# A change to a kernel

A Trainium2 kernel in raw Bass. Each change is traced through the code before it is run; then its result is given, and at the end why.

## The inputs

The reference program's inputs, by name, type and shape:

~~~text
L0_attn_x: float32 [8, 256, 128]
L0_attn_W_w: float32 [3072, 128]
L0_attn_W_b: float32 [3072]
L0_attn_out_w: float32 [128, 1024]
L0_attn_out_b: float32 [128]
L0_ffn_weight: float32 [128, 128]
L1_attn_in_proj_w: float32 [4, 512, 128]
L1_attn_conv_w: float32 [4, 256, 1, 4]
L1_attn_conv_b: float32 [4, 256]
L1_attn_x_proj_w: float32 [4, 40, 256]
L1_attn_dt_proj_w: float32 [4, 256, 8]
L1_attn_dt_proj_b: float32 [4, 256]
L1_attn_A_log: float32 [4, 256, 16]
L1_attn_D_skip: float32 [4, 256]
L1_attn_out_proj_w: float32 [4, 128, 256]
L1_attn_ln_w: float32 [4, 128]
L1_attn_ln_b: float32 [4, 128]
L1_attn_fnorm_w: float32 [128]
L1_attn_fnorm_b: float32 [128]
L1_ffn_router_w: float32 [16, 128]
L1_ffn_router_bias: float32 [16]
L1_ffn_up_proj: float32 [16, 128, 64]
L1_ffn_gate_proj: float32 [16, 128, 64]
L1_ffn_down_proj: float32 [16, 64, 128]
L1_ffn_sh_gate: float32 [128, 128]
L1_ffn_sh_up: float32 [128, 128]
L1_ffn_sh_down: float32 [128, 128]
L2_attn_wq_lin: float32 [128, 128]
L2_attn_bq_lin: float32 [128]
L2_attn_wk_lin: float32 [128, 128]
L2_attn_bk_lin: float32 [128]
L2_attn_wv_lin: float32 [128, 128]
L2_attn_bv_lin: float32 [128]
L2_attn_wq_loc: float32 [128, 128]
L2_attn_bq_loc: float32 [128]
L2_attn_wk_loc: float32 [128, 128]
L2_attn_bk_loc: float32 [128]
L2_attn_wv_loc: float32 [128, 128]
L2_attn_bv_loc: float32 [128]
L2_attn_wo: float32 [128, 128]
L2_attn_bo: float32 [128]
L2_attn_wg1: float32 [384, 128]
L2_attn_bg1: float32 [128]
L2_attn_wg2: float32 [128, 128]
L2_attn_bg2: float32 [128]
L2_attn_rel_bias: float32 [129, 16]
L2_attn_ln_g: float32 [128]
L2_attn_ln_b: float32 [128]
L2_ffn_router_w: float32 [128, 16]
L2_ffn_router_b: float32 [16]
L2_ffn_w1: float32 [16, 128, 256]
L2_ffn_b1: float32 [16, 256]
L2_ffn_w2: float32 [16, 256, 128]
L2_ffn_b2: float32 [16, 128]
L3_attn_Wqg: float32 [128, 1280]
L3_attn_Wkv: float32 [128, 1280]
L3_attn_Wout: float32 [1024, 128]
L3_ffn_qweights: int32 [6, 128, 128]
L3_ffn_scales: float32 [6, 128, 8]
L3_ffn_biases: float32 [6, 128]
L3_ffn_lora_a: float32 [6, 32, 128]
L3_ffn_lora_b: float32 [6, 128, 32]
L3_ffn_ln_gamma: float32 [3, 128]
L3_ffn_ln_beta: float32 [3, 128]
~~~

## The kernel

This version passes the check below. Parts that the changes do not touch are left out, as marked.

~~~python
from contextlib import ExitStack
import numpy as np
import concourse.bass as bass
from concourse import mybir
F32 = mybir.dt.float32
BF16 = mybir.dt.bfloat16
I32 = mybir.dt.int32
U32 = mybir.dt.uint32
ALU = mybir.AluOpType
ACT = mybir.ActivationFunctionType
AX_X = mybir.AxisListType.X
P = 128
B, S = 8, 256
TS = S // P
W = TS * P
# ... lines 16 to 51 left out
    K.live_sems = []
# ... lines 53 to 73 left out
def norm_vector(K, N, dve, link, src, n, before=None):
# ... lines 75 to 85 left out
def norm_stats(N, dve, src):
    for j in range(TS):
        i = dve.bn_stats(N.bn[:, j, :], src(j)).then_inc(N.own, 1)
# ... lines 89 to 110 left out
def stage_signed_ffn(K, tag):
    nc = K.nc
    with ExitStack() as scope:
        K.scope = scope
# ... lines 115 to 122 left out
        (sums, stats, eps_in, rstd, neg_ready, sgn_ready, xn_ready, xt_ps, xnt_ready, prod, done) = make_sems(
# ... lines 124 to 127 left out
        with nc.Block() as block:
            K.start_loads(block, tag)
            @block.vector
            def _(dve):
                xs = lambda s, j: K.x[:, s * W + j * P:s * W + (j + 1) * P]
                for n in range(B + 4):
# ... lines 134 to 162 left out
                    if 0 <= s < B:
                        dve.wait_ge(prod, s + 1)
                        x = K.x[:, s * W:(s + 1) * W]
                        dve.scalar_tensor_tensor(x, K.ps[2 + s % 2][:, 0:W], 0.5, x, ALU.mult, ALU.add).then_inc(done, 1)
                    if ahead and n == 8:
                        dve.wait_ge(done, 2)
# ... lines 169 to 183 left out
            def _(act):
                for s in range(B):
# ... lines 186 to 188 left out
                    act.activation(xnt[:, s % 2, :], K.ps[s % 2][:, 0:W], ACT.Copy).then_inc(xnt_ready, 1)
# ... lines 190 to 192 left out
            def _(pe):
                for n in range(B + 1):
# ... lines 195 to 203 left out
                    if s >= 0:
# ... lines 205 to 207 left out
                        if s >= 2:
                            pe.wait_ge(done, s - 1)
# ... lines 210 to 229 left out
def stage_softmax_attention(K, tag):
    nc = K.nc
    H, DH = 16, 64
    G = H // 2
    with ExitStack() as scope:
        K.scope = scope
# ... lines 236 to 247 left out
        (link_s, xnt_ready, v_ps, v_ready, qk_ps, qk_ready, sc_ready, max_ready, exp_ready, normed,
         pt_ps, pt_ready, av_ps, ot_ready, y_ps, done) = make_sems(
# ... lines 250 to 252 left out
        wq, wk, wv, wo = (field(K, "a0", n) for n in ("wq", "wk", "wv", "wo"))
# ... lines 254 to 258 left out
        with nc.Block() as block:
            K.start_loads(block, tag)
            @block.vector
            def _(dve):
                for sem in (qk_ready, done):
# ... lines 264 to 277 left out
                def prepare(i, s, q):
                    xs = lambda j: K.x[:, bass.ds(s * W + j * P, P)]
                    if i == STATS:
                        link = chain(dve, link_s)
                        for j in range(TS):
                            k = dve.bn_stats(N.bn[:, j, :], xs(j))
                        link(k)
                        for j in range(TS):
                            k = dve.bn_aggr(N.mv[:, j, :], N.bn[:, j, :])
                        k.then_inc(N.stats, 1)
                    if i == APPLY:
                        dve.wait_ge(N.rstd, s + 1)
                        for j in range(TS):
                            k = dve.tensor_scalar(N.out[:, j * P:(j + 1) * P], xs(j), N.mv[:, j, 0:1],
                                                  N.rs[:, j:j + 1], ALU.subtract, ALU.mult)
                        k.then_inc(N.xn, 1)
                    if i == XT:
                        dve.wait_ge(N.xt, s + 1)
                        dve.tensor_copy(xnt[:, q, :], K.ps[7][:, 0:W]).then_inc(xnt_ready, 1)
                    if i == G - 1:
                        values(s, q, 0)
                def slot(i, now, last, nxt):
# ... lines 300 to 316 left out
                    if last and i == ADD:
# ... lines 318 to 325 left out
                        dve.tensor_tensor(xs, K.ps[7][:, 0:W], xs, ALU.add).then_inc(done, 1)
# ... lines 327 to 371 left out
            def _(pe):
# ... lines 373 to 387 left out
                def transposed_input(s, free):
                    pe.wait_ge(done, free)
# ... lines 390 to 497 left out
class Router:
    def __init__(self, K, stage, pack, topk, buffers, prev):
        self.topk, self.prev = topk, prev
        self.weights, self.bias, self.weights_in = field(K, pack, "rw"), field(K, pack, "rb"), K.loaded[pack]
# ... lines 502 to 515 left out
        self.scratch = K.nc.dram_tensor(f"{stage}_comb_rows", (E, WP), F32, kind="Internal").ap()
# ... lines 517 to 593 left out
    G = E // 2
# ... lines 595 to 597 left out
        K.scope = scope
        sb = K.sb
        R, ahead = K.router, K.ahead
# ... lines 601 to 767 left out
def stage_gelu_experts(K, tag):
    nc = K.nc
    NP = B // 2
    with ExitStack() as scope:
        K.scope = scope
        sb = K.sb
        R = K.router
# ... lines 775 to 786 left out
        with nc.Block() as block:
# ... lines 788 to 836 left out
            def _(act):
                act.wait_ge(K.loaded["m2"], 16)
                STEPS = {5: "xnt", 8: "exp", 10: "combt"}
                for p in range(NP + 1):
                    for e in range(E):
                        g = p * E + e
                        if p < NP:
                            for c in range(2):
# ... lines 845 to 847 left out
                                act.activation(gelu[:, g % 2, c, :], h_bank(g, c)[:, :], ACT.Gelu,
                                               bias=b1[:, 2 * e + c:2 * e + c + 1]).then_inc(gelu_ready, 1)
# ... lines 850 to 911 left out
        K.scope = scope
# ... lines 913 to 938 left out
def state_space_layers(K, tag, m):
# ... lines 940 to 949 left out
    scratch = nc.dram_tensor(f"{tag}_bc_rows", (2 * NS, S), F32, kind="Internal").ap()
    with ExitStack() as scope:
        K.scope = scope
        N = Norm(K, tag)
        (dve_s, act_s, dve_hold, xn_ready, xin_ps, z_ps, xc_ready, z_ready, bc_ps, rows_ready, rows_out, dt_ps,
         abs_ready, exp_ready, ln_ready, plus_ready, part_ready, relu_ready, dt_sum, bias_ready, mean_ready, dt_ready, dup_ready, dus_ready, da_ready, dbu_dve, dbu_pool,
         h_ready, hc_ready, sum_done, yg_ready, out_ps, done) = make_sems(
# ... lines 957 to 985 left out
        both = lambda a: a.unsqueeze(1).broadcast_to([P, 2, C, S])
# ... lines 987 to 990 left out
        with nc.Block() as block:
            K.start_loads(block, tag)
            @block.sync
            def _(sp):
                for u in range(L * B):
# ... lines 996 to 1001 left out
                    for k in range(4):
                        if u:
                            sp.wait_ge(hc_ready, u * NP - NP + 2 * k + 2)
                        src = scratch.rearrange("(k r) t -> k (r t)", k=4)[k:k + 1, :].broadcast_to([P, 8 * S])
                        sp.dma_start(spread[:, k, :, :], src).then_inc(loaded[k], 16)
            @block.vector
            def _(dve):
# ... lines 1009 to 1036 left out
                def prepare(i, nxt, after):
                    if after and i == 2:
                        l, s, q = after
                        a = s + l * B
                        xs = lambda t: xm[:, bass.ds(s * W + t * P, P)]
                        link = chain(dve, dve_s)
                        if nxt:
                            dve.wait_ge(bias_ready, a)
                        if l > 0:
                            dve.wait_ge(done, a - B + 3)
                        else:
                            dve.wait_ge(xm_ready, s + 1)
                        for t in range(TS):
                            k = dve.bn_stats(N.bn[:, t, :], xs(t))
                        link(k)
                        for t in range(TS):
                            k = dve.bn_aggr(N.mv[:, t, :], N.bn[:, t, :])
                        k.then_inc(N.stats, 1)
                    if nxt and i == 4:
                        l, s, q = nxt
                        b = s + l * B
                        dve.wait_ge(dt_sum, b + 1)
                        dve.wait_ge(relu_ready, b + 1)
                        dve.tensor_tensor(flat(dt[:, q, :, :]), K.ps[7][:, :], flat(vw[:, :, :]), ALU.add).then_inc(dt_ready, 1)
# ... lines 1061 to 1068 left out
                def slot(i, now, last, nxt, after):
# ... lines 1070 to 1091 left out
                    prepare(i, nxt, after)
                    if now and not nxt and i == 7:
                        dve.wait_ge(done, 2 + (L - 1) * B + 2)
# ... lines 1095 to 1097 left out
                def prepare_first(i, nxt, after):
                    prepare(i, nxt, after)
# ... lines 1100 to 1109 left out
            def _(pool):
# ... lines 1111 to 1115 left out
                def prepare(i, nxt, after):
                    if after and i == 3:
                        if nxt:
                            pool.wait_ge(N.xn, after[1] + after[0] * B)
                        a = after[1] + after[0] * B
                        pool.wait_ge(N.stats, a + 1)
                        pool.sem_inc(N.pool, 1)
                        pool.tensor_scalar(nb[:, :], N.mv[:, :, 0], -1.0, None, ALU.mult).then_inc(mean_ready, 1)
                        pool.tensor_scalar(N.rs[:, :], N.mv[:, :, 1], EPS, None, ALU.add).then_inc(N.pool, 1)
                        pool.wait_ge(N.pool, 2 * (a + 1))
                        pool.tensor_tensor(N.rs[:, :], N.rs[:, :], K.neg_half[:, 0:TS], ALU.pow).then_inc(N.rstd, 1)
                        pool.wait_ge(mean_ready, a + 1)
                        pool.wait_ge(N.rstd, a + 1)
                        pool.tensor_tensor(nb[:, :], nb[:, :], N.rs[:, :], ALU.mult).then_inc(bias_ready, 1)
                    if nxt and i == 5:
                        l, s, q = nxt
                        b = s + l * B
                        pool.wait_ge(dt_ready, b + 1)
                        pool.tensor_tensor(du[:, q, :, :], dt[:, q, :, :], xc[:, q, :, :], ALU.mult).then_inc(dus_ready, 1)
                def slot(i, now, last, nxt, after):
# ... lines 1136 to 1156 left out
                    prepare(i, nxt, after)
                    if not now and i == 0:
                        route_gpsimd(K, ahead, pool, 0)
                before_units(prepare)
                over_units(pool, slot, 1)
            @block.scalar
            def _(act):
                def prepare(i, nxt, after):
# ... lines 1165 to 1172 left out
                    if nxt and i == 1:
# ... lines 1174 to 1176 left out
                        act.activation(ve[:, :, :], va[:, :, :], ACT.Exp, scale=-1.0).then_inc(exp_ready, 1)
                    if nxt and i == 2:
                        act.wait_ge(exp_ready, b + 1)
                        act.activation(vu[:, :, :], ve[:, :, :], ACT.Identity, bias=K.ones[:, 0:1]).then_inc(plus_ready, 1)
                        act.wait_ge(plus_ready, b + 1)
                        act.activation(va[:, :, :], vu[:, :, :], ACT.Identity, bias=K.ones[:, 0:1],
                                       scale=-1.0).then_inc(part_ready, 1)
                        act.activation(flat(vw[:, :, :]), K.ps[7][:, :], ACT.Relu).then_inc(relu_ready, 1)
# ... lines 1185 to 1189 left out
                    if after and i == 4:
# ... lines 1191 to 1193 left out
                        for t in range(TS):
                            k = act.activation(N.out[:, t * P:(t + 1) * P], xm[:, bass.ds(s * W + t * P, P)], ACT.Identity,
                                               bias=nb[:, t:t + 1], scale=N.rs[:, t:t + 1])
                        k.then_inc(N.xn, 1)
                    if after and i == 5:
                        act.wait_ge(N.xt, a + 1)
                        act.activation(xpad[:, q, KC - 1:KC - 1 + S], K.ps[7][:, 0:S], ACT.Identity,
                                       bias=f(l, "lnb"), scale=f(l, "lnw")).then_inc(xn_ready, 1)
                    if after and i == 7:
                        act.wait_ge(xin_ps, a + 1)
                        for c in range(C):
                            k = act.activation(xc[:, q, c, :], K.ps[7][:, c * S:(c + 1) * S], ACT.Silu,
                                               bias=f(l, "cb")[:, c:c + 1])
# ... lines 1207 to 1211 left out
                def decays(l, u, q, j):
                    g = u * NP + j
                    act.wait_ge(h_ready, g + 1)
                    for n in range(2):
                        for c in range(C):
                            o = n * C * S + c * S
                            k = c * NS + 2 * j + n
                            i = act.activation(decay(j)[:, o + 1:o + S], dt[:, q, c, 1:S], ACT.Exp,
                                               scale=aneg[:, l, k:k + 1])
# ... lines 1221 to 1226 left out
                def slot(i, now, last, nxt, after):
# ... lines 1228 to 1236 left out
                    if last and i == 4:
# ... lines 1238 to 1240 left out
                        act.activation(res[:, bass.ds(s * W, W)], y_bank(q)[:, 0:W], ACT.Copy).then_inc(done, 1)
                    prepare(i, nxt, after)
                    if not now and i == 3:
                        route_scalar(K, ahead, act, 0, "xnt")
                act.sem_inc(done, 2)
# ... lines 1246 to 1249 left out
                before_units(prepare)
# ... lines 1251 to 1256 left out
            def _(pe):
                def prepare(i, nxt, after):
# ... lines 1259 to 1278 left out
                    if nxt and i == 5:
                        pe.wait_ge(done, b + 1)
# ... lines 1281 to 1302 left out
                def slot(i, now, last, nxt, after):
                    prepare(i, nxt, after)
# ... lines 1305 to 1322 left out
                    if last and i == 3:
                        l, s, q = last
                        pe.wait_ge(yg_ready, s + l * B + 1)
                        for t in range(TS):
                            pe.matmul(y_bank(q)[:, t * P:(t + 1) * P], K.ident[:, :],
                                      xm[:, bass.ds(s * W + t * P, P)], start=True, stop=False)
                            if l + 1 == L:
                                pe.matmul(y_bank(q)[:, t * P:(t + 1) * P], K.ident[:, :],
                                          K.x[:, bass.ds(s * W + t * P, P)], start=False, stop=False)
# ... lines 1332 to 1335 left out
                def prepare_all(i, nxt, after):
                    prepare(i, nxt, after)
# ... lines 1338 to 1342 left out
def stage_window_linear_attention(K, tag):
    nc = K.nc
    H, DH = 16, 8
    G = H // 4
# ... lines 1347 to 1352 left out
    CW = P + H
    SCALE = float(np.float32(1.0 / np.sqrt(DH)))
    with ExitStack() as scope:
        K.scope = scope
# ... lines 1357 to 1359 left out
        ht = sb(f"{tag}_ht", [P, 2, W])
        band = field(K, "a2", "band").rearrange("p (h j) -> p h j", h=H)
        compact = sb(f"{tag}_compact", [P, G, CW])
        bqs = sb(f"{tag}_bq_scaled", [P, 1])
        bgh = sb(f"{tag}_bg2_half", [P, 1])
# ... lines 1365 to 1384 left out
        osb = sb(f"{tag}_out_rows", [P, G, S])
# ... lines 1386 to 1388 left out
        g1 = sb(f"{tag}_gate1", [P, S])
        gate = sb(f"{tag}_gate", [P, S])
        diff = sb(f"{tag}_diff", [P, S])
        gd = sb(f"{tag}_gate_diff", [P, S])
        ot = sb(f"{tag}_out_t", [P, S])
        (dve_s, pool_s, dve_hold, pool_hold, blocks_made, va_clear, pr_clear, masked, ht_ready, ql_ps, qm_ready, qexp_ready, kv_ps, kv_ready, kmin_ready, kexp_ready,
         kl_ready, ql_ready, kvs_ps, kvs_ready, lin_ps, lin_ready, qk_ps, qk_ready, sc_ps, max_ready, exp_ready,
         pt_ps, pt_act, pt_dve, o_ps, o_ready, comp_ps, win_ready, lw_ps, lwt_ready, diff_ready, g1_ps, g1_ready, g2_ps,
         gate_ready, ot_ready, y_ps, x_ready, done) = make_sems(
            K, tag, "dve_chain pool_chain dve_hold pool_hold row_blocks v_window_cleared probs_cleared band_masked ht_ready ql_product qmin_ready qexp_ready kv_product "
# ... lines 1399 to 1401 left out
                    "diff_ready gate1_product gate1_ready gate2_product gate_ready mix_ready y_product x_ready seq_done")
        f = lambda n: field(K, "a2", n)
        at, _ = pack_offset("a2", "wkl")
        wkv = K.pack["a2"][:, at:at + 3 * P]
# ... lines 1406 to 1411 stand in the diff
            if h < 0:
                s, h = s - 1, h + H
            if isinstance(s, int) and s < 0:
                return
# ... lines 1416 to 1419 left out
        with nc.Block() as block:
            K.start_loads(block, tag)
            @block.vector
            def _(dve):
# ... lines 1424 to 1434 left out
                link(dve.tensor_scalar(bgh[:, :], f("bg2"), 0.5, None, ALU.mult))
                dve.sem_inc(blocks_made, 1)
                def statistics(L, src, link):
                    for j in range(TS):
                        k = dve.bn_stats(L.bn[:, j, :], src(j))
# ... lines 1440 to 1443 left out
                def prepare(i, s, q):
                    if i == 2:
                        xs = lambda j: K.x[:, bass.ds(s * W + j * P, P)]
                        statistics(N, xs, chain(dve, dve_s))
                        if not (isinstance(s, int) and s == 0):
                            dve.wait_ge(x_ready, s)
                        norm_apply(N, dve, xs, s)
                    if i == 4:
                        link = chain(dve, dve_s)
                        dve.wait_ge(N.xn, s + 1)
                        statistics(M, lambda j: N.out[:, j * P:(j + 1) * P], link)
                    if i == 10:
                        dve.wait_ge(ql_ps, s + 1)
                        dve.tensor_scalar(qexp[:, :], K.ps[7][:, 0:S], f("bql"), 0.0, ALU.add, ALU.min)
                        dve.tensor_scalar(qmax[:, :], K.ps[7][:, 0:S], f("bql"), 0.0, ALU.add, ALU.max).then_inc(qm_ready, 1)
                    if i in (11, 12):
                        j = i - 11
                        dve.wait_ge(kv_ps, s * 2 + j + 1)
                        dve.tensor_tensor(kvo[:, j, 0:2 * P], K.ps[7][:, 0:2 * P], bkv, ALU.add)
                        dve.tensor_tensor(va[:, q, j, :, 0:DH], K.ps[7][:, 2 * P:3 * P].rearrange("p (h d) -> p h d", h=H),
                                          f("bvc").rearrange("p (h d) -> p h d", h=H), ALU.add).then_inc(kv_ready, 1)
                    if i == 13:
                        dve.wait_ge(kv_ready, s * 2 + 2)
                        dve.tensor_scalar(kexp[:, :, :], kvo[:, :, 0:P], 0.0, None, ALU.min).then_inc(kmin_ready, 1)
                    if i == 15:
                        dve.wait_ge(kexp_ready, s + 1)
                        dve.scalar_tensor_tensor(kl[:, :, :], kvo[:, :, 0:P], 0.0, kexp[:, :, :], ALU.max, ALU.add)\
                           .then_inc(kl_ready, 1)
                def slot(i, now, last, nxt):
                    if now:
# ... lines 1474 to 1476 left out
                        dve.wait_ge(exp_ready, s * H + i + 1)
                        dve.sem_inc(dve_hold, 1)
                        for t in range(TS):
                            k = dve.tensor_tensor_reduce(
# ... lines 1481 to 1487 stand in the diff
                            link = chain(dve, dve_s)
                            lp = K.ps[7][:, 0:TS * LW].rearrange("p (t e) -> p t e", t=TS)
                            dve.wait_ge(lin_ps, s + 1)
                            link(dve.tensor_scalar(den[:, :], lp[:, :, P], 1e-6, None, ALU.add))
# ... lines 1492 to 1495 left out
                    if last and i == 5:
                        s, q = last
                        link = chain(dve, dve_s)
                        cp = K.ps[6][:, 0:TS * CW].rearrange("p (t e) -> p t e", t=TS)
                        dve.wait_ge(comp_ps, s + 1)
                        link(dve.reciprocal(winv[:, :, :], cp[:, :, P:CW]))
# ... lines 1502 to 1504 left out
                                                  winv[:, t, :].unsqueeze(2).broadcast_to([P, H, DH]), ALU.mult)
                        k.then_inc(win_ready, 1)
                    if last and i == 13:
                        s, q = last
# ... lines 1509 to 1515 stand in the diff
                    if at and at[2] in BY_DVE:
                        s, q, h = at
                        dve.wait_ge(o_ps, s * G + h // 4 + 1)
# ... lines 1519 to 1521 left out
                    if now and not nxt and i in AHEAD:
                        if i == 1:
                            dve.wait_ge(ahead.weights_in, 16)
                            dve.wait_ge(done, 2)
                        route_vector(K, ahead, dve, 0, AHEAD[i])
                for i in range(H):
                    if i == 11:
                        dve.wait_ge(va_clear, 1)
                    prepare(i, 0, 0)
# ... lines 1531 to 1535 left out
            def _(pool):
# ... lines 1537 to 1542 left out
                def prepare(i, s, q):
                    if i == 2:
                        norm_pool(K, N, pool, s)
                    if i == 4:
                        link = chain(pool, pool_s)
                        pool.wait_ge(M.stats, s + 1)
                        pool.sem_inc(pool_hold, 1)
                        link(pool.tensor_scalar(M.rs[:, :], M.mv[:, :, 1], EPS, None, ALU.add))
                        link(pool.tensor_tensor(M.rs[:, :], M.rs[:, :], K.neg_half[:, 0:TS], ALU.pow))
                        for j in range(TS):
                            k = pool.tensor_scalar(M.out[:, j * P:(j + 1) * P], N.out[:, j * P:(j + 1) * P],
                                                   M.mv[:, j, 0:1], M.rs[:, j:j + 1], ALU.subtract, ALU.mult)
                        k.then_inc(M.xn, 1)
                    if i == 8:
                        link = chain(pool, pool_s)
                        xs = K.x[:, bass.ds(s * W, W)]
                        pool.wait_ge(N.xn, s + 1)
                        pool.sem_inc(pool_hold, 1)
                        link(pool.tensor_tensor(xs, xs, N.out[:, :], ALU.add))
                        xs = xs.rearrange("p (t e) -> p t e", t=TS)
                        pool.tensor_tensor(xs, xs, f("bo").unsqueeze(1).broadcast_to([P, TS, P]), ALU.add).then_inc(x_ready, 1)
                    if i == 13:
                        pool.wait_ge(qexp_ready, s + 1)
                        if not (isinstance(s, int) and s == 0):
                            pool.wait_ge(lin_ps, s)
                        pool.tensor_tensor(ql[:, :], qmax[:, :], qexp[:, :], ALU.add).then_inc(ql_ready, 1)
                def slot(i, now, last, nxt):
# ... lines 1570 to 1573 left out
                    if last and i == 11:
                        s, q = last
                        link = chain(pool, pool_s)
                        pool.wait_ge(gate_ready, s + 1)
                        pool.sem_inc(pool_hold, 1)
                        link(pool.tensor_scalar(gd[:, :], gate[:, :], 1.0, 0.5, ALU.add, ALU.mult))
                        pool.wait_ge(diff_ready, s + 1)
                        link(pool.tensor_tensor(gd[:, :], gd[:, :], diff[:, :], ALU.mult))
                        pool.tensor_tensor(ot[:, :], gd[:, :], lwt[:, 1, :], ALU.add).then_inc(ot_ready, 1)
                    if nxt:
                        prepare(i, *nxt)
                    if now and not nxt and i == 3:
                        route_gpsimd(K, ahead, pool, 0)
                def constants():
# ... lines 1588 to 1590 left out
                    link(pool.memset(compact[:, :, :], 0.0))
                    for g in range(G):
                        rows = compact[:, g, 32 * g:32 * g + 32].rearrange("p (r d) -> p r d", r=4)
                        pool.affine_select(out=rows, in_=rows, compare_op=ALU.not_equal, fill=1.0, base=0,
                                           pattern=[[-32, 4], [-1, DH]], channel_multiplier=1)
                        sums = compact[:, g, P + 4 * g:P + 4 * g + 4]
# ... lines 1597 to 1604 left out
                for i in range(H):
                    prepare(i, 0, 0)
# ... lines 1607 to 1610 left out
            def _(act):
                act.wait_ge(K.loaded["a2"], 16)
                act.wait_ge(blocks_made, 2)
                def prepare(i, s, q):
                    if i == 8:
                        act.wait_ge(M.xt, s + 1)
                        act.activation(ht[:, q, :], K.ps[7][:, 0:W], ACT.Identity, bias=f("lnb"),
                                       scale=f("lng")).then_inc(ht_ready, 1)
                    if i == 11:
                        act.wait_ge(qm_ready, s + 1)
                        act.activation(qexp[:, :], qexp[:, :], ACT.Exp).then_inc(qexp_ready, 1)
                    if i == 14:
                        act.wait_ge(kmin_ready, s + 1)
                        act.activation(kexp[:, :, :], kexp[:, :, :], ACT.Exp).then_inc(kexp_ready, 1)
                        act.wait_ge(qk_ps, s + 1)
                        act.activation(qc[:, q, :], K.ps[7][:, 0:S], ACT.Identity, bias=bqs[:, :], scale=SCALE)
                    if i in (14, 15):
                        for g in ((0,), (1, 2, 3))[i - 14]:
                            act.activation(km[:, q, g, :], K.ps[7][:, S:2 * S], ACT.Identity, bias=bkm[:, g:g + 1],
                                           scale=rows_of[:, g:g + 1]).then_inc(qk_ready, 1)
                def slot(i, now, last, nxt):
                    at = lagged(i, 7, H, now, last)
                    if at and at[2] % 4 == 0:
                        s, q, h = at
                        act.wait_ge(o_ps, s * G + h // 4 + 3)
# ... lines 1636 to 1645 stand in the diff
                        act.wait_ge(pt_ps, s * H + i + 1)
                        for t in range(TS):
                            k = act.activation(pr[:, i % 4, t, KEY0[t]:KEY0[t] + KW], sc[:, i % 4, t, :], ACT.Exp,
                                               bias=mn[:, i, t:t + 1], scale=-1.0)
# ... lines 1650 to 1661 left out
                    if nxt:
                        prepare(i, *nxt)
# ... lines 1664 to 1669 left out
                for i in range(H):
                    prepare(i, 0, 0)
# ... lines 1672 to 1674 left out
            def _(pe):
# ... lines 1676 to 1678 left out
                def prepare(i, s, q):
                    hj = lambda j: ht[:, q, j * P:(j + 1) * P]
                    if i == 8:
                        norm_tensor(K, M, pe, s, K.ps[7])
                    if i == 10:
                        pe.wait_ge(ht_ready, s + 1)
                        pe.matmul(K.ps[7][:, 0:S], f("wql"), ht[:, q, :], start=True, stop=True).then_inc(ql_ps, 1)
                    if i == 11:
                        pe.wait_ge(qm_ready, s + 1)
                        pe.matmul(K.ps[7][:, 0:3 * P], hj(0), wkv, start=True, stop=True).then_inc(kv_ps, 1)
                    if i == 12:
                        pe.wait_ge(kv_ready, s * 2 + 1)
                        pe.matmul(K.ps[7][:, 0:3 * P], hj(1), wkv, start=True, stop=True).then_inc(kv_ps, 1)
                    if i == 14:
                        pe.wait_ge(kv_ready, s * 2 + 2)
                        pe.matmul(K.ps[7][:, 0:S], f("wqc"), ht[:, q, :], start=True, stop=True)
                        pe.matmul(K.ps[7][:, S:2 * S], f("wkc"), ht[:, q, :], start=True, stop=True).then_inc(qk_ps, 1)
                def slot(i, now, last, nxt):
                    if now:
                        s, q = now
                        g = i // 4
                        if i % 4 == 0:
# ... lines 1701 to 1703 left out
                            for t in range(TS):
                                for r in range(4):
                                    k = pe.matmul(K.ps[r][:, t * KW:(t + 1) * KW],
                                                  qc[32 * r:32 * r + 32, q, t * P:(t + 1) * P],
# ... lines 1708 to 1728 stand in the diff
                                pe.wait_ge(lwt_ready, last[0] + 1)
                        prepare(i, *nxt)
                    if now and not nxt and i == 8:
                        pe.wait_ge(ahead.weights_in, 16)
# ... lines 1733 to 1740 left out
                    if at:
                        s, q, h = at
                        pe.wait_ge(exp_ready, s * H + h + 5)
                        wait_copied(pe, s, h - 2)
                        for c in range(TS):
                            for t in range(TS):
# ... lines 1747 to 1752 stand in the diff
                        if now:
                            pe.wait_ge(lin_ready, now[0] + 1)
                        else:
                            pe.wait_ge(ahead.combt, 1)
                        for n, src in enumerate((lin[:, q, :, :], win[:, :, :])):
                            for t in range(TS):
                                k = pe.transpose(K.ps[7][:, n * S + t * P:n * S + (t + 1) * P], src[:, t, :], K.ident[:, :])
                        k.then_inc(lw_ps, 1)
                    at = lagged(i, 6, H, now, last)
                    if at and at[2] % 4 == 0:
                        s, q, h = at
                        g = h // 4
                        wait_copied(pe, s, max(n for n in BY_DVE if n < h + 4))
                        wait_copied(pe, s, max(n for n in BY_ACT if n < h + 4))
                        if g:
# ... lines 1768 to 1775 stand in the diff
                            for r in range(4):
                                k = pe.matmul(K.ps[6][32 * r:32 * r + 32, 0:S], va[:, q, c, h + r, :],
                                              pt[:, (h + r) % 8, c, :], start=(c == 0), stop=(c == TS - 1))
# ... lines 1779 to 1808 stand in the diff
                    prepare(i, 0, 0)
                over_sequences(pe, slot, H, TAIL)
def stage_quantised_ffn(K, tag):
    nc = K.nc
    NB, NP = 3, B // 2
    N = NB * NP
    with ExitStack() as scope:
        K.scope = scope
# ... lines 1817 to 1845 left out
        with nc.Block() as block:
            K.start_loads(block, tag)
            @block.vector
            def _(dve):
# ... lines 1850 to 1866 left out
                if first:
# ... lines 1868 to 1871 left out
                    link(dve.tensor_tensor(w[:, :], w[:, :], f("scale"), ALU.mult))
# ... lines 1873 to 1937 left out
            def _(act):
# ... lines 1939 to 1944 left out
                for m in range(N + 2):
                    n = m - 2
                    if 0 <= n < N:
# ... lines 1948 to 1950 left out
                        act.activation(gt[:, n % 2, :], yn[:, n % 2, :], ACT.Gelu, bias=f("bet")[:, n // NP:n // NP + 1],
                                       scale=f("gam")[:, n // NP:n // NP + 1]).then_inc(gt_ready, 1)
                    if m < N:
# ... lines 1954 to 1956 left out
                        act.activation(sq[:, m % 2, :], y_bank(m)[:, :], ACT.Square, bias=b1(m)).then_inc(sq_ready, 1)
                        if m >= 3:
                            act.wait_ge(yn_ready, m - 2)
                        act.activation(yc[:, m % 3, :], y_bank(m)[:, :], ACT.Identity, bias=b1(m)).then_inc(y_ready, 1)
# ... lines 1961 to 2032 left out
def stage_squared_relu_attention(K, tag):
    nc = K.nc
    H, DK, DV = 16, 16, 64
    G = 4
    TINY = 1e-24
    with ExitStack() as scope:
        K.scope = scope
        sb = K.sb
        N = Norm(K, tag)
        xnt = sb(f"{tag}_xnt", [P, W])
# ... lines 2043 to 2072 left out
        (dve_s, pool_s, rows_made, xnt_ready, qk_ps, qk_sq, qk_sb, nrm_ps, nrm_read, v_ps, v_sq, v_sb, v_summed, guarded, nv_ready,
         nkv_ready, roots, scale_ready, g_ps, silu_ready, g_ready, sc_ps, rel_act, rel_dve, at_ready, o_ps, o_sq, og_ready,
         on_ps, oroot, n_ready, inverse_n, th_ready, fac_ready, fac_ps, outt_ready, y_ps, done) = make_sems(
            K, tag, "dve_chain pool_chain row_masks xnt_ready qk_product qk_squares qk_ready norm_product norm_read v_product "
                    "v_squares v_ready v_squares_summed sums_guarded v_norm_ready kv_norm_ready roots_ready scale_ready "
                    "gate_product silu_ready gate_ready scores_product relu_by_scalar relu_by_vector attention_ready "
# ... lines 2079 to 2090 left out
        with nc.Block() as block:
            K.start_loads(block, tag)
            @block.vector
            def _(dve):
# ... lines 2095 to 2098 left out
                def prepare(i, s, q):
                    xs = lambda j: K.x[:, bass.ds(s * W + j * P, P)]
                    if i == 0:
                        link = chain(dve, dve_s)
                        for j in range(TS):
                            k = dve.bn_stats(N.bn[:, j, :], xs(j))
# ... lines 2105 to 2108 left out
                    if i == 1:
# ... lines 2110 to 2112 left out
                        for j in range(TS):
                            k = dve.scalar_tensor_tensor(N.out[:, j * P:(j + 1) * P], xs(j), N.mv[:, j, 0:1],
# ... lines 2115 to 2117 left out
                    if i == 2:
                        dve.wait_ge(N.xt, s + 1)
                        dve.tensor_copy(xnt[:, :], K.ps[6][:, 0:W]).then_inc(xnt_ready, 1)
# ... lines 2121 to 2155 left out
                def slot(i, now, last, nxt):
# ... lines 2157 to 2164 left out
                    if last and i == 15:
                        s, q = last
                        dve.wait_ge(y_ps, s + 1)
                        xs = K.x[:, bass.ds(s * W, W)]
                        dve.tensor_tensor(xs, K.ps[5][:, 0:W], xs, ALU.add).then_inc(done, 1)
# ... lines 2170 to 2177 left out
                    if nxt:
                        prepare(i, *nxt)
# ... lines 2180 to 2250 left out
            def _(act):
                act.sem_inc(og_ready, 2)
                def prepare(i, s, q):
                    if i == 3:
                        for c in range(2):
                            act.wait_ge(qk_ps, s * 2 + c + 1)
                            act.activation(sq[:, c, :], K.ps[qk_bank[c]][:, :], ACT.Square).then_inc(qk_sq, 1)
                    if i in VALUES:
                        n = VALUES[i]
                        act.wait_ge(v_sb, s * 4 + n + 1)
                        if n >= 2:
                            act.wait_ge(v_summed, s * 4 + n - 1)
                        act.activation(vsq[:, n % 2, :], v[:, q, n // 2, (n % 2) * 512:(n % 2 + 1) * 512],
                                       ACT.Square).then_inc(v_sq, 1)
                    if i == 11:
                        act.wait_ge(guarded, s + 1)
                        act.activation(nv[:, :, :], ssc[:, 1, :, :], ACT.Sqrt).then_inc(nv_ready, 1)
                    if i == 12:
                        act.wait_ge(nkv_ready, s + 1)
                        act.activation(rkv[:, :, :], nkv[:, :, :], ACT.Sqrt).then_inc(roots, 1)
                    if i in (12, 13, 14, 15):
                        n = i - 12
                        act.wait_ge(g_ps, s * 4 + n + 1)
                        act.activation(gt[:, q, n, :], K.ps[6 + n % 2][:, :], ACT.Silu).then_inc(silu_ready, 1)
                    if i == 15:
                        act.wait_ge(silu_ready, s * 4 + 4)
                        act.activation(gt[:, q, :, :], gt[:, q, :, :], ACT.Tanh).then_inc(g_ready, 1)
                def slot(i, now, last, nxt):
                    if now and i % 2 == 0:
# ... lines 2280 to 2284 left out
                        for j in range(TS):
                            k = act.activation(rel[:, i % 4, j, :], K.ps[i % 4][:, j * S:(j + 1) * S], ACT.Relu,
                                               scale=scl[:, q, j, i:i + 1])
# ... lines 2288 to 2300 left out
                    if last and i == 6:
                        s, q = last
                        act.wait_ge(n_ready, s + 1)
                        act.activation(th[:, :], n2[:, :], ACT.Tanh).then_inc(th_ready, 1)
# ... lines 2305 to 2310 left out
            def _(pe):
# ... lines 2312 to 2314 left out
                def prepare(i, s, q):
# ... lines 2316 to 2366 left out
                def slot(i, now, last, nxt):
# ... lines 2368 to 2413 left out
                    if at_ and at_[2] % 2 == 1:
# ... lines 2415 to 2418 left out
                        if b == 0:
# ... lines 2420 to 2424 left out
                            if g == 3 and later:
                                pe.wait_ge(done, s)
# ... lines 2427 to 2455 left out
    K = Core()
    K.nc = nc
# ... lines 2458 to 2461 left out
        K.sem_scope = ctx.enter_context(ExitStack())
        K.live_sems = []
        K.scope = ctx
        K.sb = lambda name, shape, dt=F32: K.scope.enter_context(nc.sbuf_tensor(name, shape, dt))
        K.psum = ctx.enter_context(nc.psum_tensor("banks", [P, 8 * 512], F32))
        K.ps = [K.psum[:, i * 512:(i + 1) * 512] for i in range(8)]
        K.x = K.sb("x", [P, B * W])
        K.ident = K.sb("identity", [P, P])
        K.neg_half = K.sb("neg_half", [P, 8])
        K.neg_one = K.sb("neg_one", [P, 1])
        K.ones = K.sb("ones", [P, P])
        K.iota16 = K.sb("iota16", [P, E])
        K.qw = K.sb("qweights", [P, 6 * P], I32)
        K.f3_w = K.sb("f3_weights", [P, 6 * P])
        K.f3_b = K.sb("f3_bias", [P, 6])
# ... lines 2477 to 2481 left out
        K.pack = {p: region[REGION[p]] for p in used}
        K.loaded = {p: ctx.enter_context(nc.semaphore(f"loaded_{p}")) for p in (*used, "ffn")}
        K.loaded_x = [ctx.enter_context(nc.semaphore(f"loaded_x{n}")) for n in range(2)]
        K.loaded_q, K.consts_ready, K.const_chain, K.stored = (
            ctx.enter_context(nc.semaphore(n)) for n in
            ("loaded_q", "consts_ready", "const_chain", "stored"))
        K.N_CONST = 1
# ... lines 2489 to 2497 left out
        K.start_loads = start_loads
# ... lines 2499 to 2517 left out
        K.late_consts = late_consts
        buffers = router_buffers(K)
        K.ahead = None
# ... lines 2521 to 2533 left out
def host_arrays(i):
# ... lines 2535 to 2547 left out
    g["a0"] = dict(ffn=i["L0_ffn_weight"].T, wq=Ww[:1024].T, wk=Ww[1024:2048].T, wv=Ww[2048:].T,
                   wo=kpm(i["L0_attn_out_w"].T), bq=cols(Wb[:1024], 8), bk=cols(Wb[1024:2048], 8),
                   bv=rows(Wb[2048:]), bo=rows(i["L0_attn_out_b"]))
    g["m1"] = dict(rw=i["L1_ffn_router_w"].T, rb=np.tile(rows(i["L1_ffn_router_bias"]), (1, 2)),
                   up=i["L1_ffn_up_proj"].transpose(1, 0, 2).reshape(P, -1),
                   gate=i["L1_ffn_gate_proj"].transpose(1, 0, 2).reshape(P, -1),
# ... lines 2554 to 2609 left out
~~~

## The check

Each version is built for the chip and then run in the instruction-level simulator with its race detector on. The run must end, and the outputs must be finite and agree with the reference within bounds. A version can fail by a data race, a semaphore race, a deadlock, NaN or inf, wrong values, a read of memory that it has not written, or a refusal by the build. The simulator fills memory that was never written with NaN and refuses most reads of bytes that still belong to an earlier tile.

## Change 1, to the kernel above

~~~diff
--- before.py
+++ after.py
@@ -1406,6 +1406,7 @@
         at, _ = pack_offset("a2", "bkl")
         bkv = K.pack["a2"][:, at:at + 2 * P]
         TAIL = 15
+        mix_bank = K.ps[6][:, S:2 * S]
         BY_DVE = tuple(h for h in range(H) if h % 8 in (1, 4, 6))
         BY_ACT = tuple(h for h in range(H) if h not in BY_DVE)
         def wait_copied(eng, s, h):
@@ -1481,7 +1482,7 @@
                                 sc[:, i % 4, t, :], K.ps[i % 4][:, t * KW:(t + 1) * KW],
                                 band[:, i, BAND0[t]:BAND0[t] + KW], -1.0, 3e38, ALU.add, ALU.min, mn[:, i, t:t + 1])
                         k.then_inc(max_ready, 1)
-                        if i == 2:
+                        if i == 3:
                             dve.wait_ge(kvs_ps, s + 1)
                             dve.tensor_copy(kvs[:, :], K.ps[7][:, 0:LW]).then_inc(kvs_ready, 1)
                         if i == 4:
@@ -1509,7 +1510,7 @@
                         xs = K.x[:, bass.ds(s * W, W)]
                         dve.wait_ge(x_ready, s + 1)
                         dve.wait_ge(y_ps, s + 1)
-                        dve.tensor_tensor(xs, K.ps[6][:, 0:W], xs, ALU.add).then_inc(done, 1)
+                        dve.tensor_tensor(xs, mix_bank, xs, ALU.add).then_inc(done, 1)
                     if nxt:
                         prepare(i, *nxt)
                     at = lagged(i, 2, H, now, last)
@@ -1636,10 +1637,10 @@
                         act.activation(osb[:, h // 4, :], K.ps[6][:, 0:S], ACT.Copy).then_inc(o_ready, 1)
                     if last and i == 8:
                         act.wait_ge(g1_ps, last[0] + 1)
-                        act.activation(g1[:, :], K.ps[6][:, 0:S], ACT.Relu, bias=f("bg1")).then_inc(g1_ready, 1)
+                        act.activation(g1[:, :], mix_bank, ACT.Relu, bias=f("bg1")).then_inc(g1_ready, 1)
                     if last and i == 10:
                         act.wait_ge(g2_ps, last[0] + 1)
-                        act.activation(gate[:, :], K.ps[6][:, 0:S], ACT.Tanh, bias=bgh[:, :], scale=0.5).then_inc(gate_ready, 1)
+                        act.activation(gate[:, :], mix_bank, ACT.Tanh, bias=bgh[:, :], scale=0.5).then_inc(gate_ready, 1)
                     if now:
                         s, q = now
                         act.wait_ge(max_ready, s * H + i + 1)
@@ -1708,21 +1709,29 @@
                                                   km[32 * r:32 * r + 32, q, g, KEY0[t]:KEY0[t] + KW],
                                                   start=True, stop=True)
                             k.then_inc(sc_ps, 1)
-                        if i == 1:
+                        if i == 2:
                             pe.wait_ge(kl_ready, s + 1)
                             pe.wait_ge(qk_ready, s * G + G)
                             for j in range(TS):
                                 k = pe.matmul(K.ps[7][:, 0:LW], kl[:, j, :], kvo[:, j, P:2 * P + 1],
                                               start=(j == 0), stop=(j == TS - 1))
                             k.then_inc(kvs_ps, 1)
-                        if i == 3:
+                        if i == 4:
                             pe.wait_ge(kvs_ready, s + 1)
                             pe.wait_ge(ql_ready, s + 1)
                             for t in range(TS):
                                 k = pe.matmul(K.ps[7][:, t * LW:(t + 1) * LW], ql[:, t * P:(t + 1) * P], kvs[:, :],
                                               start=True, stop=True)
                             k.then_inc(lin_ps, 1)
-                    if nxt:
+                    if last and i == 4:
+                        s, q = last
+                        pe.wait_ge(o_ready, s * G + G)
+                        for t in range(TS):
+                            for g in range(G):
+                                k = pe.matmul(K.ps[6][:, t * CW:(t + 1) * CW], osb[:, g, t * P:(t + 1) * P],
+                                              compact[:, g, :], start=(g == 0), stop=(g == G - 1))
+                        k.then_inc(comp_ps, 1)
+                    if nxt and i != 10:
                         if i == 8 and now:
                             pe.wait_ge(lin_ready, now[0] + 1)
                             if last:
@@ -1747,6 +1756,8 @@
                                 k = pe.transpose(K.ps[4 + h % 2][:, c * S + t * P:c * S + (t + 1) * P],
                                                  pr[:, h % 4, t, c * P:(c + 1) * P], K.ident[:, :])
                         k.then_inc(pt_ps, 1)
+                    if nxt and i == 10:
+                        prepare(i, *nxt)
                     if last and i == 6:
                         s, q = last
                         pe.wait_ge(win_ready, s + 1)
@@ -1768,8 +1779,6 @@
                             pe.wait_ge(o_ready, s * G + g)
                         elif last:
                             pe.wait_ge(win_ready, last[0] + 1)
-                        if g == 1 and last:
-                            pe.wait_ge(gate_ready, last[0] + 1)
                         if g == 2 and last:
                             pe.wait_ge(done, last[0] + 1)
                         for c in range(TS):
@@ -1779,30 +1788,19 @@
                         k.then_inc(o_ps, 1)
                     if last:
                         s, q = last
-                        if i == 4:
-                            pe.wait_ge(o_ready, s * G + G)
-                            for t in range(TS):
-                                for g in range(G):
-                                    k = pe.matmul(K.ps[6][:, t * CW:(t + 1) * CW], osb[:, g, t * P:(t + 1) * P],
-                                                  compact[:, g, :], start=(g == 0), stop=(g == G - 1))
-                            k.then_inc(comp_ps, 1)
                         if i == 7:
                             pe.wait_ge(lwt_ready, s + 1)
-                            if now:
-                                pe.wait_ge(o_ready, now[0] * G + 1)
                             for n, src in enumerate((lwt[:, 0, :], lwt[:, 1, :], ht[:, q, :])):
-                                k = pe.matmul(K.ps[6][:, 0:S], f("wg1")[:, n * P:(n + 1) * P], src,
+                                k = pe.matmul(mix_bank, f("wg1")[:, n * P:(n + 1) * P], src,
                                               start=(n == 0), stop=(n == 2))
                             k.then_inc(g1_ps, 1)
                         if i == 9:
                             pe.wait_ge(g1_ready, s + 1)
-                            pe.matmul(K.ps[6][:, 0:S], f("wg2"), g1[:, :], start=True, stop=True).then_inc(g2_ps, 1)
+                            pe.matmul(mix_bank, f("wg2"), g1[:, :], start=True, stop=True).then_inc(g2_ps, 1)
                         if i == 12:
                             pe.wait_ge(ot_ready, s + 1)
-                            if now:
-                                pe.wait_ge(o_ready, now[0] * G + 2)
                             for j in range(TS):
-                                k = pe.matmul(K.ps[6][:, j * P:(j + 1) * P], ot[:, j * P:(j + 1) * P], f("wo"),
+                                k = pe.matmul(mix_bank[:, j * P:(j + 1) * P], ot[:, j * P:(j + 1) * P], f("wo"),
                                               start=True, stop=True)
                             k.then_inc(y_ps, 1)
                 for i in range(H):
~~~

### Trace

1. Hunks in order.
- `mix_bank = K.ps[6][:, S:2 * S]` names columns 256 to 511 of bank 6.
- The DVE `kvs` copy moves from slot 2 to slot 3 (bank 7, `kvs_ps`, `kvs_ready`).
- The DVE residual add reads `mix_bank` instead of `K.ps[6][:, 0:W]`.
- The ACT `g1` and `gate` activations read `mix_bank`.
- The PE `kvs_ps` product moves from slot 1 to 2 and the `lin_ps` product from 3 to 4.
- The PE `comp_ps` product moves ahead of `prepare` and the transposes in slot 4.
- PE `prepare` at slot 10 moves behind the transposes.
- The `gate_ready` wait before group g == 1 goes.
- In slots 7 and 12 the waits on `o_ready` go, and the g1, g2 and y products write `mix_bank`.

2. Shapes. S = 256 and W = 256, so `mix_bank` is [128, 256] fp32, the upper 1 KiB of one 2 KiB bank. The residual add has one PSUM input and `xs` in SBUF, both 256 wide. The y product writes `mix_bank[:, j * P:(j + 1) * P]`, inside the view. ACT reading PSUM is legal. The name is bound before the engine functions are built.

3. The kvs move: does it make a cycle or a stale read? PE slot 2 waits `kl_ready >= s+1` (DVE preparation 15) and `qk_ready` (ACT preparations 14 and 15), both from before the sequence starts. DVE slot 3 waits `kvs_ps >= s+1`, given in PE slot 2. PE slot 4 waits `kvs_ready >= s+1`, given in DVE slot 3. DVE slot 4 waits `lin_ps >= s+1`, given in PE slot 4 by code that needs nothing from DVE slot 4. The chain only runs forward. The next printed writer of bank 7 is the transpose pair at last, i == 6, which waits `lin_ready >= now+1`, so the DVE reading of `lp` is done by then.

4. comp moved up in slot 4. It writes columns 0 to 2·144−1 = 287 of bank 6, which overlaps 32 columns of `mix_bank`. Is any of that still read? It waits `o_ready >= s*G + G`: group 3 of the last sequence was multiplied at lag 6 (slot 18, i == 2 as last) and copied at lag 7 (i == 3). The previous sequence's y was read before `done`, and group g == 2 waits `done >= last+1`. The comp result is read by DVE at i == 5, and `win_ready` is waited for in slot 6 before group 0 of now. Clean.

5. `prepare` at 10 behind the transposes. The transposes of head 8 wait for exp 8 (`exp_ready >= s*H+13`) and for the copy of head 6. ACT's exp 8 stands in its slot 8. DVE preparation 10 waits `ql_ps`, and head 6's copy falls to DVE (6 is in BY_DVE: 1, 4, 6, 9, 12, 14), but ahead of it. The last BY_DVE copy due is head 6, in DVE slot 8. No cycle.

6. Accumulation bits. Each o group, `start=(c == 0)` to `stop`, is issued whole before g1, g2 or y begins, so a start that clears bits over the whole bank strikes no open sum. PE matmuls complete in program order. Values survive.

7. Removed wait at g == 1. What reads bank 6 there? Take the first slots with both sequences, last = 0, now = 1.
- PE slot 9: waits `g1_ready >= 1`, writes `mix_bank` with wg2, raises `g2_ps` to 1.
- ACT slot 10: `act.wait_ge(g2_ps, 1)`, then `act.activation(gate[:, :], mix_bank, ACT.Tanh, ...)` reads bank 6, all 128 partitions.
- PE slot 10: `lagged(i, 6, ...)` gives h = 4, g = 1, and the matmuls write `K.ps[6][32 * r:32 * r + 32, 0:S]`, all four quadrants of bank 6.

Bytes differ (256 to 511 against 0 to 255), but the bank and quadrants are the same. The Trainium skill's PSUM page says a TensorE write and a ScalarE read in one bank and quadrant collide even at disjoint columns, and that ordering must go by bank × quadrant.

8. Does another wait order the two? PE's waits in slot 10 before the o group are:
- exp 8, issued by ACT in slot 8;
- the copy of head 6;
- `ht_ready`, whose preparation 8 lies in ACT slot 8;
- copies through heads 6 and 7, which are lag 2 and so end in slot 9 (the ACT copy lines are left out, and the lag is read from the DVE's `lagged(i, 2, ...)`);
- `o_ready >= 1*4 + 1 = 5`, from ACT's copy of group 0 in slot 7.

All of these precede the Tanh in ACT's queue, so none implies it has finished. The first printed PE wait behind it is exp 10, in slot 12. In the other direction, ACT waits only for `g2_ps`, which was raised before the o group. Nothing orders the pair. The old `gate_ready` wait did.

9. Slot 12. ACT slot 11 copies group 1 from `K.ps[6][:, 0:S]`. PE slot 12 writes `mix_bank` after `ot_ready >= s+1`, which comes from Pool's slot 11 through `gate_ready` (ACT slot 10) and `diff_ready`. Does PE wait for a later ACT instruction here? Its transposes of head 10 in slot 12 wait for exp 10, which precedes the group 1 copy in ACT's slot 11 queue. So this pair is likely not covered without the removed wait.

10. Slot 7. PE writes g1 into `mix_bank` while ACT's slot 7 copies group 0 of now from columns 0 to 255. PE waits `lwt_ready`, whose producer is left out. The transposes in slot 7 wait for exp 6 only, from slot 6. This may be a second unordered pair, but the printed lines do not settle it.

11. Slots 13 and 14. DVE reads `mix_bank` in slot 13, and PE writes group 2 in slot 14 behind `done >= last+1`, so that pair is ordered. Group 0 in slot 6 follows `win_ready`. ACT's `g1` read in slot 8 precedes the wg2 write through `g1_ready`.

12. Weighing. The moved kvs, lin, comp and preparation blocks hold, and no value or deadlock fault shows. The certain fault is the pair in bank 6 at slot 10: PE's group 1 write against ACT's Tanh read, unordered from the second sequence on, with slot 7 possibly reached earlier as the same kind. The forecast is a data race reported as a PSUM bank conflict. The remaining doubt is whether disjoint columns are flagged.

Verdict before the run: it fails with a data race (chance of passing: 8 in 100).

### Result

The version failed with a data race.

~~~text
PsumBankConflict: PSUM bank conflict (core 0): Activation READ(banks) and the earlier PE WRITE(banks) both use PSUM bank 6, partitions 0-31, and nothing orders them: the earlier instruction is PE instruction #3681 and engine Activation is only synchronized with PE instructions through #3674.
Prior Instruction I-17508 :  PE Matmult out=[dt.float32@banks_set+3328:[[4096, 128], [1, 256]]] in=[dt.float32@at2_ht_set:[[512, 128], [1, 256]], dt.float32@weights_r0_set+1667:[[8664, 128], [1, 128]]] start_tensor_calc=False stop_tensor_calc=True tile_size=(128, 128) tile_position=(0, 0)  update:S[at2_gate1_product]++1
Current Instruction I-16726 : ACT Activation wait:S[at2_out_product]>=R[Activation_tmp_16723] out=[dt.float32@at2_out_rows_set:[[1024, 128], [1, 256]]] in=[dt.float32@banks_set+3072:[[4096, 128], [1, 256]], 0, 1, 0] func=ActivationFunctionType.Copy  update:S[at2_out_ready]++1
~~~

## Why change 1 failed

Another version passed the same check. Against the failing version (the hunks that bear on the fault; 2 others are left out):

~~~diff
--- before.py
+++ after.py
@@ -1406,7 +1406,6 @@
         at, _ = pack_offset("a2", "bkl")
         bkv = K.pack["a2"][:, at:at + 2 * P]
         TAIL = 15
-        mix_bank = K.ps[6][:, S:2 * S]
         BY_DVE = tuple(h for h in range(H) if h % 8 in (1, 4, 6))
         BY_ACT = tuple(h for h in range(H) if h not in BY_DVE)
         def wait_copied(eng, s, h):
@@ -1779,6 +1778,8 @@
                             pe.wait_ge(o_ready, s * G + g)
                         elif last:
                             pe.wait_ge(win_ready, last[0] + 1)
+                        if g == 1 and last:
+                            pe.wait_ge(gate_ready, last[0] + 1)
                         if g == 2 and last:
                             pe.wait_ge(done, last[0] + 1)
                         for c in range(TS):
@@ -1790,17 +1791,21 @@
                         s, q = last
                         if i == 7:
                             pe.wait_ge(lwt_ready, s + 1)
+                            if now:
+                                pe.wait_ge(o_ready, now[0] * G + 1)
                             for n, src in enumerate((lwt[:, 0, :], lwt[:, 1, :], ht[:, q, :])):
-                                k = pe.matmul(mix_bank, f("wg1")[:, n * P:(n + 1) * P], src,
+                                k = pe.matmul(K.ps[6][:, 0:S], f("wg1")[:, n * P:(n + 1) * P], src,
                                               start=(n == 0), stop=(n == 2))
                             k.then_inc(g1_ps, 1)
                         if i == 9:
                             pe.wait_ge(g1_ready, s + 1)
-                            pe.matmul(mix_bank, f("wg2"), g1[:, :], start=True, stop=True).then_inc(g2_ps, 1)
+                            pe.matmul(K.ps[6][:, 0:S], f("wg2"), g1[:, :], start=True, stop=True).then_inc(g2_ps, 1)
                         if i == 12:
                             pe.wait_ge(ot_ready, s + 1)
+                            if now:
+                                pe.wait_ge(o_ready, now[0] * G + 2)
                             for j in range(TS):
-                                k = pe.matmul(mix_bank[:, j * P:(j + 1) * P], ot[:, j * P:(j + 1) * P], f("wo"),
+                                k = pe.matmul(K.ps[6][:, j * P:(j + 1) * P], ot[:, j * P:(j + 1) * P], f("wo"),
                                               start=True, stop=True)
                             k.then_inc(y_ps, 1)
                 for i in range(H):
~~~

The reported pair sits in slot 7. The PE write goes to `banks+3328`, which is 6·512 + 256, or `mix_bank`. It reads `at2_ht` and raises `at2_gate1_product`, so it is the last of the three g1 matmuls. The ACT read at `banks+3072` is `act.activation(osb[:, h // 4, :], K.ps[6][:, 0:S], ACT.Copy)`, likely the copy of group 0 of `now`.

In slot 6 PE multiplies group 0 and raises `o_ps`, and in slot 7 it goes on to g1. The copy waits only for `o_ps`, which was raised before g1. So ACT knows PE through #3674, while the write is #3681. In the other direction, the change deleted `pe.wait_ge(o_ready, now[0] * G + 1)`, so nothing printed holds g1 until the copy ends.

Moving g1 to columns 256 to 511 separates the bytes, not the bank. The deciding rule is one of bank and quadrant, given by the message and by the Trainium skill's PSUM page. The restored wait in slot 7 cures this pair, because `o_ready` is raised by the copy itself. Going back to columns 0 to 255 is not what orders it.

A chip would be harmed if the two overlap in time. That page measures a TensorE write against a ScalarE read as `PSUM_COLLISION` even at disjoint columns, mostly with wrong data read. This kernel on a chip: not run.

The trace in hindsight. The forecast was right. Step 7 decided it with the bank and quadrant rule, but on the slot 10 pair. The message names the pair that step 10 left open, so that doubt is settled.

Step 12 is false in ranking: "The certain fault is the pair in bank 6 at slot 10". The reported one is g1 against the copy, in slot 7.

Step 10 is false in "wait for exp 6 only": the transposes in slot 7 are of head 5, so they wait for exp 5 and also run `wait_copied(pe, s, h - 2)`, head 3, and neither covers the slot 7 copy.

Step 8 is false in "All of these precede the Tanh in ACT's queue": head 6 is in BY_DVE, so its copy stands in DVE's queue. It still does not wait for the Tanh, so the conclusion stands.

The slot 10 race is likely real, though no message names it; the passing version restores its `gate_ready` wait. Steps 5, 8, 9 and 10 lean on the left-out line that sets the lag of the transposes, and step 10 on the left-out producer of `lwt_ready`.

To carry over. When a PSUM product is moved to other columns of the same bank and waits are dropped on that ground, check each dropped wait by bank and quadrant: find the other engine's access that it held apart, starting with the earliest slot.
